# A change to a kernel

A Trainium2 kernel in raw Bass. Each change is traced through the code before it is run; then its result is given, and at the end why.

## The inputs

From the reference program:

~~~python
kernel_name = 'mk_gnn_preln_d4_gnn_r16_ca5f5a'
~~~

The reference program's inputs, by name, type and shape:

~~~text
x: float32 [6250, 128]
src: int32 [206250]
dst: int32 [206250]
edge_attr_10: float32 [206250, 10]
edge_weight: float32 [206250]
L0_gnn_weight: float32 [128, 128]
L0_gnn_bias: float32 [128]
L0_gnn_gamma: float32 [128]
L0_gnn_beta: float32 [128]
L1_gnn_Wq: float32 [128, 128]
L1_gnn_bq: float32 [128]
L1_gnn_Wk: float32 [128, 128]
L1_gnn_bk: float32 [128]
L1_gnn_Wv: float32 [128, 128]
L1_gnn_bv: float32 [128]
L1_gnn_We: float32 [128, 10]
L1_gnn_Wskip: float32 [128, 128]
L1_gnn_bskip: float32 [128]
L1_gnn_gamma: float32 [128]
L1_gnn_beta: float32 [128]
L2_gnn_W: float32 [128, 128]
L2_gnn_b: float32 [128]
L3_gnn_W: float32 [128, 128]
L3_gnn_W_self: float32 [128, 128]
~~~

## The kernel

This version passes the check below. Parts that the changes do not touch are left out, as marked.

~~~python
from contextlib import ExitStack
import concourse.bass as bass
from concourse import mybir
f32, bf16, i32, i16 = mybir.dt.float32, mybir.dt.bfloat16, mybir.dt.int32, mybir.dt.int16
ALU = mybir.AluOpType
ACT = mybir.ActivationFunctionType
AX = mybir.AxisListType
ENG = mybir.EngineType
P = 128
CH = 16
GR = 4
TABLES = 8
MASKED = 1.0e30
NOTHING = 1.0e29
LN_EPS = BN_EPS = 1e-5
def gnn_kernel(nc, x, src, dst, ea, ew, w0, b0, g0, be0, wq, bq, wk, bk, wv, bv, we, wskip, bskip,
               g1, be1, w2, b2, w3, wself, out):
    N, F = x.shape
    E = src.shape[0]
    ED = ea.shape[1]
    assert F == P
    W = (N + P - 1) // P
    NP = W * P
    T = (E + P - 1) // P
    PB = (T + W - 1 + P - 1) // P
    PC = PB * P
    NCH = PC // CH
    assert NCH % 2 == 0
    X1 = 1 + ED
    FX = F + X1
    SCALE = float(F) ** -0.5
    FAR = 1 << 13
    assert FAR >= NP + P
    FULL = N // P
    REST = N - FULL * P
    BLK = [(b, min(4, W - b)) for b in range(0, W, 4)]
    NB = len(BLK)
    QB = [(b, min(3, W - b)) for b in range(0, W, 3)]
    NQ = len(QB)
    assert N % 2 == 0
    FW = N // 2
    FP = T + FW - 1
    NBK = (FP + 63) // 64
    FB = NBK // 2
    assert FB * P == FP and FP == NBK * 64
    FA = (FW + P - 1) // P
    J = 2 * W
    HB = 16
    AK = W + 2
    def dram(name, shape, dt):
        return nc.dram_tensor(name, shape, dt).ap()
    W1 = W + 1
    ROWS = P * W1
    def by_partition(t):
        return t.rearrange("(p w) f -> p w f", p=P)
# ... lines 56 to 67 left out
    with ctx:
        def sb(name, shape, dt=f32):
            return ctx.enter_context(nc.sbuf_tensor(name, shape, dt))
        def sem(name):
            return ctx.enter_context(nc.semaphore(name))
        X = sb("X", [P, W, F])
        NH = max(W * F, CH * FX + CH * P + 13 * P + GR * P // 2)
        NR1 = max((3 * W * FX + 1) // 2, 5 * CH * P, 4 * PC, FB * 2 * P, (3 * W * P + 1) // 2, 2 * TABLES * 4 * P)
        hflat = sb("H", [P, NH])[:, :]
        H = hflat[:, 0:W * F].rearrange("p (w f) -> p w f", f=F)
        HT = sb("HT", [P, max(NP, 2 * P * ED + PC, 2 * PC, 3 * CH * P)])[:, :]
        accflat = sb("ACC", [P, max(W * FX, 2 * PC + FW + 1, 3 * FP // 2)])[:, :]
        ACC = accflat[:, 0:W * FX].rearrange("p (w f) -> p w f", f=FX)
        r1 = sb("R1", [P, NR1])[:, :]
        R2 = sb("R2", [P, 2 * CH * P], f32)
        G = sb("G", [P, CH, FX])
# ... lines 84 to 94 left out
        row = sb("row", [P, 1])
        ident = sb("ident", [P, P])
        ident_b = sb("ident_b", [P, P], bf16)
        ones = sb("ones", [P, P])
        ones_b = sb("ones_b", [P, 1], bf16)
        zeros = sb("zeros", [P, P])
        far = sb("far", [P, P], i32)
        dinv = sb("dinv", [P, W])
# ... lines 103 to 107 left out
        WT = sb("WT", [P, 4, P])
        C = sb("C", [P, FX])
        VX = sb("VX", [P, X1])
        VXT = sb("VXT", [X1, P])
        r2b = R2[:, :].bitcast(bf16)
        def pairs(ap):
            return ap.rearrange("p (b e) -> p b e", e=P)
# ... lines 115 to 188 left out
        h_rem = accflat[:, 0:W * F].rearrange("p (w f) -> p w f", f=F)
        Q3 = r1.bitcast(bf16)[:, 0:3 * W * FX].rearrange("p (t w f) -> p t w f", t=3, w=W)
        QT = accflat[:, 0:NP]
        member = r2b[:, 0:2 * CH * P].rearrange("p (u j e) -> p u j e", u=2, j=CH)
        penalty = r2b[:, 2 * CH * P:4 * CH * P].rearrange("p (u j e) -> p u j e", u=2, j=CH)
        G_att = [G[:, :, :], hflat[:, 0:CH * FX].rearrange("p (j f) -> p j f", f=FX)]
        at = CH * FX
        locrow = hflat[:, at:at + CH * P].bitcast(bf16).rearrange("p (u m) -> p u m", u=2)
        at += CH * P
        masked = hflat[:, at:at + 8 * P].rearrange("p (j e) -> p j e", e=P)
        at += 8 * P
        ET = hflat[:, at:at + 4 * P].rearrange("p (j n) -> p j n", n=P)
        at += 4 * P
        ST = hflat[:, at:at + P].bitcast(bf16)[0:3 * GR, :].rearrange("r (g e) -> r g e", g=2)
# ... lines 203 to 206 left out
        winrow = R2[:, 0:PC // 2].bitcast(i16)
        qrem = R2[:, 0:6 * FX].rearrange("p (i f) -> p i f", f=FX)
        EXT = r1[0:X1, 0:NP]
        FG = (FB + 3) // 4
        ew_rows = [R2[:, b * P:(b + 1) * P] for b in range(2 * CH)]
        ew_rows += [G[:, :, :].rearrange("p j f -> p (j f)")[:, b * P:(b + 1) * P] for b in range(FB - 2 * CH)]
        BW = [o[:, 0:NP].rearrange("p (w c) -> p w c", w=W) for o in (r1, hflat)]
# ... lines 214 to 225 left out
        AGT = hflat[:, 0:NP]
        unordered = sb("unordered", [P, 1], i32)
        junk = sb("junk", [P, 2, FX])
        parts = sb("parts", [P, 2, 3 * GR], bf16)
        rem_s = sb("rem_s", [P, 2, GR])
        picks = sb("picks", [P, GR])
        psum = ctx.enter_context(nc.psum_tensor("psum", [P, 8, 512], f32))
        rows_ps = psum[0:3 * GR, 5, 2 * P:2 * P + P // 2].bitcast(bf16)
        def bank4(b):
            return psum[:, b, :].rearrange("p (k f) -> p k f", f=P)
        def dep(s):
            return psum[:, s // 3, (s % 3) * FX:(s % 3 + 1) * FX]
        s_w = sem("weights_loaded")
        s_wt = sem("weights_transposed")
# ... lines 240 to 360 left out
        TAIL = T * P - E
        assert 0 < TAIL and 0 < REST
        def fills(t, fill, m, end):
            for r0, r1_, c0 in [(T - 1, T, (P - TAIL) * m)] + [(r, min(r + P, end), 0) for r in range(T, end, P)]:
                for c in range(c0, P * m, P):
                    n = min(P, P * m - c)
                    yield t[r0:r1_, c:c + n], fill[0:r1_ - r0, 0:n]
        dst_fills = list(fills(dst_all, far[:, :], 1, PC + 1))
        src_ew_fills = list(fills(src_t, zeros[:, :].bitcast(i32), 1, PC)) + list(fills(ew_t, zeros[:, :], 1, PC))
        attr_fills = list(fills(ea_t, zeros[:, :], ED, PC))
        WEIGHTS = 16 * (7 + 1 + 9 + 3)
        DST_PADS, PADS, ATTR_PADS = 16 * (1 + len(dst_fills)), 16 * (2 + len(src_ew_fills)), 16 * (1 + len(attr_fills))
        def load_windows(eng, first, n):
            return nc.values_load_multi_w_load_instructions(
                win[0:1, bass.ds(first, n)], engines=[eng], min_val=0, max_val=W - 1,
                skip_runtime_bounds_check_because="a count of at most W - 1 boundaries")[1]
        def load_flag(eng):
            return nc.values_load_multi_w_load_instructions(
                unordered[0:1, 0:1], engines=[eng], min_val=0, max_val=P,
                skip_runtime_bounds_check_because="a count of partitions")[1][0]
        LAST = 20
        TURNS = (PC - 54) // 32 + 1
        assert PC >= 64
        def there(i, k):
            return not isinstance(i, int) or 0 <= i + k < PC
        def peeled(i):
            return isinstance(i, int)
        def attention(eng, body):
            for k in range(-4, LAST, 2):
                body(0, k)
            with eng.Fori(0, 32 * (TURNS - 1) + 1, 32) as i:
                for k in range(LAST, LAST + 32, 2):
                    body(i, k)
            for k in range(LAST, PC + LAST - 32 * TURNS, 2):
                body(32 * TURNS, k)
        def two(bank, k, width):
            return psum[:, bank + k // 2 % 2, k % 2 * width:(k % 2 + 1) * width]
        def groups_of(q):
            b, i = q // 4, q % 4
            if not 1 <= b <= NBK:
                return range(0)
            return range(NB * (b - 1) + NB * i // 4, NB * (b - 1) + NB * (i + 1) // 4)
        def loop(eng, body, n, *args, first=0):
            with eng.Fori(first, n - 2 * CH + 1, 2 * CH) as i:
                for u in range(2):
                    body(i, u, *args)
        @block.sync
        def _(sp):
# ... lines 409 to 423 left out
            for part, value in attr_fills:
                sp.dma_start(part, value).then_inc(s_pade, 16)
            sp.dma_start(by_partition(table)[:, W, :], zeros[:, :]).then_inc(s_tab, 16)
            sp.dma_start(agg_d[0][W * P:AK * P, :].rearrange("(k p) f -> p k f", p=P),
                         zeros[:, :].unsqueeze(1).broadcast_to([P, AK - W, F])).then_inc(s_hinit, 16)
            sp.dma_start(agg_d[1].rearrange("(p k) f -> p k f", p=P),
                         zeros[:, :].unsqueeze(1).broadcast_to([P, AK, F])).then_inc(s_hinit, 16)
            sp.wait_ge(s_order, 1)
            sp.dma_start(tile_dst.bitcast(i32), dst_t.rearrange("(b p) e -> p b e", p=P)).then_inc(s_tdst, 16)
# ... lines 433 to 467 left out
            def load_attention(i, u):
                sp.wait_ge(s_mem, i + CH * u + CH)
                rows = loc_p[bass.ds(i + CH * u, CH), :].rearrange("(a j) e -> a (j e)", a=1)
                sp.dma_start(locrow[:, u, :], rows.broadcast_to([P, CH * P])).then_inc(s_lr[u], 2 * CH)
                for h in range(0, CH, CH // 2):
                    sp.wait_ge(s_use, i + CH * u + h + CH // 2)
                    sp.dma_start(G_att[u][:, h:h + CH // 2, F + 1:FX],
                                 ea_p[bass.ds(i + CH * u + h, CH // 2), :].rearrange("j (e a) -> e j a", a=ED)
                                 ).then_inc(s_ea[2 * u + 2 * h // CH], 2 * CH)
# ... lines 477 to 558 left out
            def gather_attrs(k):
                if k == 0:
                    pool.wait_ge(s_pade, ATTR_PADS)
                    pool.wait_ge(s_hsplit, 1)
                if k >= 2:
                    pool.wait_ge(s_eaw[k % 2], 16 * (k // 2))
                tile = bass.IndirectOffsetOnAxis(ap=toff[:, k:k + 1], axis=0)
                pool.indirect_dma_start(out=rows_ea[:, k % 2, :], out_offset=None, in_=ea_t, in_offset=tile).then_inc(s_eag[k % 2], 16)
            def add_nodes(l):
                for b in range(NBK):
                    first = pool.value_load(node0[0:1, b:b + 1], min_val=0, max_val=2 * FW - 2)
                    pool.wait_ge(s_me, l * NBK + b + 1)
                    if l * NBK + b > 0:
                        pool.wait_ge(s_pd, 16 * (l * NBK + b))
                    pool.dma_start(agg_d[l][bass.ds(first, P), :], node_s[:, b % 2, :], accum_op=ALU.add).then_inc(s_pd, 16)
                    if l == 0 and b % 4 == 3 and b // 4 < PB:
                        gather_attrs(b // 4)
# ... lines 576 to 595 left out
        def _(v):
            steps = [0]
            def step(ins):
                steps[0] += 1
                ins.then_inc(s_d, 1)
                v.wait_ge(s_d, steps[0])
            def tt(o, a, b, op):
                return v.tensor_tensor(o, a, b, op)
            def ts(o, a, s1, s2, op0, op1=ALU.bypass):
                return v.tensor_scalar(o, a, s1, s2, op0, op1)
            def reduce(o, a, op=ALU.add):
                return v.tensor_reduce(out=o, in_=a, op=op, axis=AX.X)
# ... lines 608 to 611 left out
            step(v.memset(ones_b[:, :], 1.0))
            step(v.memset(zeros[:, :], 0.0))
            step(v.memset(far[:, :], FAR))
            step(v.memset(att[:, :, :], 0.0))
            step(v.memset(X[:, FULL, :], 0.0))
            step(ts(ident[:, :], iota[:, :], row[:, 0:1], None, ALU.is_equal))
            step(v.tensor_copy(ident_b[:, :], ident[:, :]))
            step(ts(thr, iota[:, 0:K1], 1.0, float(P), ALU.add, ALU.mult))
            step(ts(pair, iota[:, 0:PB], float(P), row[:, 0:1], ALU.mult, ALU.add))
# ... lines 621 to 642 left out
            def placing(done, base, k, m):
                n = [0]
                def do(ins):
                    n[0] += 1
                    ins.then_inc(done, 1)
                    v.wait_ge(done, base + k * m + n[0])
                return do
# ... lines 650 to 759 left out
            PG = (PB + 3) // 4
# ... lines 761 to 812 left out
            def pair_one_hots(q):
                u, at = q % 2, slice(q * HB, (q + 1) * HB)
                if q >= 2:
                    v.wait_ge(s_bm, 2 * q - 2)
                twos = "p (g q) -> p g q"
                tt(hot_s[:, u], sl_c[:, at].rearrange(twos, q=2).unsqueeze(2).broadcast_to([P, HB // 2, P, 2]),
                   ramp.unsqueeze(1).broadcast_to([P, HB // 2, P, 2]), ALU.is_equal)
                tt(hot_v[:, u], val_c[:, at].rearrange(twos, q=2).unsqueeze(2).broadcast_to([P, HB // 2, J, 2]),
                   ramp[:, 0:J, :].unsqueeze(1).broadcast_to([P, HB // 2, J, 2]), ALU.is_equal).then_inc(s_o1, 1)
            def add_parts(l, b):
                n = l * NBK + b
                v.wait_ge(s_ag, n + 1)
                if n >= 2:
                    v.wait_ge(s_mg, n - 1)
                ts(merge_s[:, b % 2, :], iota[:, :], mcol[:, b:b + 1], None, ALU.is_equal)
                reduce(sum_s[:, b % 2, :], psum[:, 4 + b % 2, 0:3 * F].rearrange("p (k f) -> p f k", k=3)).then_inc(s_zr, 1)
# ... lines 829 to 881 left out
            for q, (w0_, n) in enumerate(QB):
                v.wait_ge(s_qh, q + 1)
                high = Q3[:, 0, w0_:w0_ + n, :]
                rem = qrem[:, 3 * (q % 2):3 * (q % 2) + n, :]
                step(tt(rem, psum[:, 4 + q % 2, 0:n * FX].rearrange("p (w f) -> p w f", f=FX), high, ALU.subtract))
                v.sem_inc(s_qs, 1)
                step(v.tensor_copy(Q3[:, 1, w0_:w0_ + n, :], rem))
                step(tt(Q3[:, 2, w0_:w0_ + n, :], rem, Q3[:, 1, w0_:w0_ + n, :], ALU.subtract))
            step(v.memset(accflat[:, 0:W * FX], 0.0))
            v.wait_ge(s_tab, 32)
            v.wait_ge(s_trc, 2 * NB)
# ... lines 893 to 901 left out
            def attention_vector(i, k):
# ... lines 903 to 913 left out
                for j in range(2):
# ... lines 915 to 925 left out
                    if there(i, k - 20):
# ... lines 927 to 933 left out
                        rows = ACC[:, bass.ds(windows[0][(k - 20 + j) % 4], 1), :].rearrange("p a f -> p (a f)")
                        v.scalar_tensor_tensor(rows, rows, corr[:, b:b + 1], two(6, k - 20 + j, FX), ALU.mult,
                                               ALU.add).then_inc(s_acc, 1)
                    g = (k // GR) % 2
# ... lines 938 to 951 left out
                    if there(i, k):
# ... lines 953 to 957 left out
                        if peeled(i) and there(i, k + j - 2):
                            v.wait_ge(s_dot, p + j - 1)
                        v.tensor_tensor_reduce(out=junk[:, j, :], in0=two(0, k + j, FX),
                                               in1=G_att[s // CH][:, s % CH, :], scale=1.0, scalar=0.0, op0=ALU.mult,
                                               op1=ALU.add, accum_out=score[:, s % CH:s % CH + 1]).then_inc(s_dot, 1)
# ... lines 963 to 970 left out
            step(v.reciprocal(den, den))
            step(tt(ACC, ACC, den.unsqueeze(2).broadcast_to([P, W, FX]), ALU.mult))
            v.sem_inc(s_agn, 1)
            batch_norm(1, 2, cols[:, 5:6])
# ... lines 975 to 987 left out
            def add_sources(n):
                w0_, k = BLK[n % NB]
                o = HT[:, w0_ * P:(w0_ + k) * P]
                v.wait_ge(s_tm, n + 1)
                if n < NB:
                    v.tensor_copy(o, psum[:, 5 + n % 3, 0:k * P]).then_inc(s_ta, 1)
                else:
                    v.wait_ge(s_ta, n - NB + 1)
                    tt(o, o, psum[:, 5 + n % 3, 0:k * P], ALU.add).then_inc(s_ta, 1)
            for q in range(4 * NBK + 6):
                u, at = q % 2, slice(q * HB, (q + 1) * HB)
                due = list(groups_of(q - 2))
                twos = "p (g q) -> p g q"
                if q < 4 * NBK:
                    if q >= 2:
                        v.wait_ge(s_wb, 4 * q - 4)
                    tt(hot_s2[:, u], sl_c[:, at].rearrange(twos, q=2).unsqueeze(2).broadcast_to([P, HB // 2, P, 2]),
                       ramp2.unsqueeze(1).broadcast_to([P, HB // 2, P, 2]), ALU.is_equal)
                    if q >= 1:
                        v.wait_ge(s_wo, q)
                    tt(hot_v2, val_c[:, at].rearrange(twos, q=2).unsqueeze(2).broadcast_to([P, HB // 2, J, 2]),
                       ramp2[:, 0:J, :].unsqueeze(1).broadcast_to([P, HB // 2, J, 2]), ALU.is_equal).then_inc(s_hv, 1)
                for n in due[0:1]:
                    add_sources(n)
                for k in range(3):
                    if q < 4 * NBK:
                        if k == 0:
                            v.wait_ge(s_hv, q + 1)
                        ins = tt(hot_w[u][k], hot_v2, w_c[k][:, at].rearrange(twos, q=2).unsqueeze(2).broadcast_to([P, HB // 2, J, 2]),
                                 ALU.mult)
                        if k == 2:
                            ins.then_inc(s_wo, 1)
                    for n in due[k + 1:k + 2]:
                        add_sources(n)
            def add_blocks(use):
                for b, (w0_, n) in enumerate(BLK):
                    v.wait_ge(s_mo, use * NB + b + 1)
                    o = X[:, w0_:w0_ + n, :]
                    tt(o, o, bank4(2 + b % 2)[:, 0:n, :], ALU.add).then_inc(s_moc, 1)
                v.wait_ge(s_moc, (use + 1) * NB)
            add_blocks(3)
            layer_norm(3)
            v.sem_inc(s_h, 1)
            v.wait_ge(s_hhi, 2)
            step(tt(h_rem, H, H3[:, :, 0, :], ALU.subtract))
            step(v.tensor_copy(H3[:, :, 1, :], h_rem))
            step(tt(H3[:, :, 2, :], h_rem, H3[:, :, 1, :], ALU.subtract))
            v.sem_inc(s_hsplit, 1)
            for b in range(NBK):
                add_parts(1, b)
            v.wait_ge(s_sum, 32)
            v.sem_inc(s_z, 1)
            add_blocks(4)
        @block.tensor
        def _(t):
            def mm(o, lhs_t, rhs, start=True, stop=True):
                return nc.tensor.matmul(o, lhs_t, rhs, start=start, stop=stop)
            t.wait_ge(s_w, WEIGHTS)
            t.wait_ge(s_const, 1)
            for k, m in enumerate((1, 2, 3, 4)):
                nc.tensor.transpose(bank4(6)[:, k, :], Wm[:, m, :], ident[:, :])
            nc.tensor.transpose(psum[0:X1, 5, 0:P], VX[:, :], ident[:, :]).then_inc(s_wt, 1)
            t.wait_ge(s_cmp, 1)
            mm(psum[:, 7, 0:1], ones[:, :], order).then_inc(s_cmps, 1)
            t.wait_ge(s_cw, 1)
            t.wait_ge(s_wtc, 1)
            for b in range((W1F + 511) // 512):
                at = slice(512 * b, min(W1F, 512 * b + 512))
                o = psum[:, b, 0:at.stop - at.start]
                mm(o, upper, in_window[:, at], stop=False)
                last_ins = mm(o, ones[:, :], before_window[:, at], start=False)
            last_ins.then_inc(s_cws, 1)
            t.wait_ge(s_cntk, 1)
            mm(psum[:, 7, 0:K1], ones[:, :], cnt_k).then_inc(s_aps, 1)
            t.wait_ge(s_fd, 1)
            for b in range(PB):
                last_ins = mm(psum[:, 6, 0:FA], tile_b[:, b, :], tile_a[:, b, :], start=b == 0, stop=b == PB - 1)
            last_ins.then_inc(s_hs, 1)
            t.wait_ge(s_fd, 2)
            mm(psum[:, 6, P:P + FA], until, hist, stop=False)
            mm(psum[:, 6, P:P + FA], ones[:, :], hist_x, start=False).then_inc(s_hs, 1)
            t.wait_ge(s_fd, 3)
            for a in range(FA):
                last_ins = mm(psum[:, 6, 2 * P:2 * P + FB], bnd_r[:, a, :], bnd_c[:, a, :], start=a == 0, stop=a == FA - 1)
            last_ins.then_inc(s_hs, 1)
            t.wait_ge(s_fd, 4)
            mm(psum[:, 6, 3 * P:3 * P + FB], until, step_at, stop=False)
            mm(psum[:, 6, 3 * P:3 * P + FB], ones[:, :], step_x, start=False).then_inc(s_hs, 1)
            t.wait_ge(s_fd, 6)
            for k in range(4):
                last_ins = mm(psum[:, 7, k * FB:(k + 1) * FB], spread[:, k, :], wof_f)
            last_ins.then_inc(s_hs, 1)
            PG = (PB + 3) // 4
            t.wait_ge(s_loc, 1)
            def to_columns(a, rows):
                for g in range(PG):
                    n = min(4, PB - 4 * g)
                    for j in range(n):
                        last_ins = nc.tensor.transpose(bank4(g)[:, j, :], rows[:, 4 * g + j, :], ident[:, :])
                    last_ins.then_inc(s_pt, 1)
            assert PG <= 4
            t.wait_ge(s_srcf, 1)
            to_columns(0, rows_srcf)
            t.wait_ge(s_ptd, PG)
            t.wait_ge(s_fval, 1)
            for g in range((FB + 3) // 4):
                if g >= 2:
                    t.wait_ge(s_ftv, g - 1)
                    t.wait_ge(s_fts, g - 1)
                for k, rows in enumerate((fine_dst, fine_src)):
                    for j in range(min(4, FB - 4 * g)):
                        last_ins = nc.tensor.transpose(bank4(2 * k + g % 2)[:, j, :], rows[:, 4 * g + j, :], ident[:, :])
                    last_ins.then_inc(s_ft, 1)
            t.wait_ge(s_fval, 2)
            for b in range(NBK):
                last_ins = mm(psum[:, 4, b:b + 1], in_pair[:, 64 * b:64 * b + 64, :].rearrange("p q d -> p (q d)"), ones_b[:, :])
            last_ins.then_inc(s_hs, 1)
            t.wait_ge(s_fval, 3)
            for b in range(NBK):
                last_ins = mm(psum[:, 5, 0:W], node_l[:, b, :], node_w[:, b, :], start=b == 0, stop=b == NBK - 1)
            last_ins.then_inc(s_deg, 1)
            t.wait_ge(s_dg, 1)
            def build(b, u):
                n = 8 * b + u
                if u % 2 == 0:
                    t.wait_ge(s_o1, n // 2 + 1)
                if n >= 2:
                    t.wait_ge(s_ev, n - 1)
                for k in range(8):
                    q = 8 * (u % 2) + k
                    last_ins = mm(psum[:, 2 * (u % 2) + k // 4, k % 4 * P:k % 4 * P + J],
                                  hot_s[:, n // 2 % 2, q // 2, :, q % 2], hot_v[:, n // 2 % 2, q // 2, :, q % 2])
                last_ins.then_inc(s_bm, 1)
            def aggregate(l, b, block, windows):
                for w in windows:
                    last_ins = mm(psum[:, 4 + b % 2, 0:3 * F], block[:, w, :], H3[:, w, :, :].rearrange("p k f -> p (k f)"),
                                  start=w == 0, stop=w == W - 1)
                if w == W - 1:
                    last_ins.then_inc(s_ag, 1)
            def merge(l, b):
                n = l * NBK + b
                t.wait_ge(s_zr, n + 1)
                if n >= 2:
                    t.wait_ge(s_me, n - 1)
                mm(psum[:, 6 + b % 2, 0:F], merge_s[:, b % 2, :], sum_s[:, b % 2, :]).then_inc(s_mg, 1)
            def transposes(use, view, rows=P):
                t.wait_ge(s_trc, use * NB)
                for b, (w0_, n) in enumerate(BLK):
                    if b >= 2:
                        t.wait_ge(s_trc, use * NB + b - 1)
                    for j in range(n):
                        last_ins = nc.tensor.transpose(bank4(b % 2)[0:rows, j, :], view(w0_ + j), ident[:, :])
                    last_ins.then_inc(s_tr, 1)
            def products(use, emit):
                t.wait_ge(s_moc, use * NB)
                for b, (w0_, n) in enumerate(BLK):
                    if b >= 2:
                        t.wait_ge(s_moc, use * NB + b - 1)
                    emit(2 + b % 2, w0_, n).then_inc(s_mo, 1)
            def transposes_back(l):
                t.wait_ge(s_bn, l + 1)
                for b, (w0_, n) in enumerate(BLK):
                    if b >= 2:
                        t.wait_ge(s_btc, l * NB + b - 1)
                    for j in range(n):
                        w = w0_ + j
                        m = min(P, N - w * P)
                        last_ins = nc.tensor.transpose(bank4(4 + b % 2)[0:m, j, :], HT[:, w * P:w * P + m], ident[:, :])
                    last_ins.then_inc(s_bt, 1)
            for b in range(NBK + 2):
                for u in range(8):
                    if b < NBK:
                        build(b, u)
                    if 1 <= b <= NBK and u >= 1:
                        if u == 1:
                            t.wait_ge(s_ev, 8 * b)
                            if b == 1:
                                t.wait_ge(s_hsplit, 1)
                            if b >= 3:
                                t.wait_ge(s_zr, b - 2)
                        aggregate(0, b - 1, adj[:, (b - 1) % 2], range(7 * (u - 1), 7 * u))
                    if u == 4 and b >= 2:
                        merge(0, b - 2)
            t.sem_inc(s_use, 32)
            t.wait_ge(s_z, 1)
            transposes(0, lambda w: ACC[:, w, 0:F])
            t.wait_ge(s_trc, NB)
            products(0, lambda bank, w, n: mm(psum[:, bank, 0:n * P], Wm[:, 0, :], HT[:, w * P:(w + n) * P]))
            transposes_back(0)
            t.wait_ge(s_h, 2)
            t.wait_ge(s_btc, NB)
            transposes(1, lambda w: H[:, w, :])
            t.wait_ge(s_trc, 2 * NB)
            products(1, lambda bank, w, n: mm(psum[:, bank, 0:n * P], WT[:, 0, :], HT[:, w * P:(w + n) * P]))
            t.wait_ge(s_moc, 2 * NB)
            for q, (w0_, n) in enumerate(QB):
                if q >= 2:
                    t.wait_ge(s_qs, q - 1)
                for j in range(n):
                    last_ins = mm(psum[:, 4 + q % 2, j * FX:(j + 1) * FX], QT[:, (w0_ + j) * P:(w0_ + j + 1) * P], C[:, :])
                last_ins.then_inc(s_q, 1)
            t.wait_ge(s_att, 1)
            score = att[:, 0, :]
            windows = [None]
            def attention_tensor(i, k):
                p = i + k
                if there(i, k - 18):
                    t.wait_ge(s_etc, p - 16)
                    if there(i, k - 22):
                        t.wait_ge(s_acc, p - 20)
                    for s in ((k - 18) % 32, (k - 18) % 32 + 1):
                        mm(two(6, s, FX), ET[:, s % 4, :], G_att[s // CH][:, s % CH, :]).then_inc(s_use, 1)
                if k % GR == 2 and there(i, k - 10):
                    t.wait_ge(s_stc, p - 6)
                if there(i, k - 16):
                    t.wait_ge(s_exp, p - 14)
                    if peeled(i) and there(i, k - 20):
                        t.wait_ge(s_etc, p - 18)
                    for q in (k - 16, k - 15):
                        nc.tensor.transpose(two(4, q, P), masked[:, q % 8, :], ident[:, :]).then_inc(s_et, 1)
                if k % GR == 0 and there(i, k - 8):
                    t.wait_ge(s_slo, p - 4)
                    if peeled(i) and there(i, k - 18):
                        t.wait_ge(s_etc, p - 16)
                    nc.tensor.transpose(rows_ps, parts[:, k // GR % 2, :], ident_b[:, :]).then_inc(s_str, GR)
                if there(i, k - 2):
                    t.wait_ge(s_dot, p)
                if there(i, k - 10):
                    if peeled(i) and there(i, k - 14):
                        t.wait_ge(s_min, p - 12)
                    for q in (k - 10, k - 9):
                        mm(two(2, q, P), pick[:, q % GR, :], ST[:, q // GR % 2, :]).then_inc(s_row, 1)
                if there(i, k + 2):
                    s0 = (k + 2) % 32
                    if k == LAST:
                        windows[0] = load_windows(ENG.PE, p, 4)
                    if s0 % CH == 0:
                        t.wait_ge(s_mem, 32 + p + 2 + CH)
                    for s in (s0, s0 + 1):
                        for part in range(3):
                            ins = mm(two(0, s, FX), member[:, s // CH, s % CH, :],
                                     Q3[:, part, bass.ds(windows[0][s % 4], 1), :].rearrange("p a f -> p (a f)"),
                                     start=part == 0, stop=part == 2)
                        ins.then_inc(s_qe, 1)
                if k % 4 == 0 and there(i, k + 4):
                    windows[0] = load_windows(ENG.PE, p + 4, 4)
            attention(t, attention_tensor)
            t.wait_ge(s_agn, 1)
            transposes(2, lambda w: ACC[:, w, 0:F])
            transposes(3, lambda w: ACC[:, w, F:FX], rows=X1)
            t.wait_ge(s_trc, 4 * NB)
            def attention_out(bank, w, n):
                nodes = slice(w * P, (w + n) * P)
                o = psum[:, bank, 0:n * P]
                mm(o, WT[:, 1, :], AGT[:, nodes], stop=False)
                mm(o, VXT[:, :], EXT[:, nodes], start=False, stop=False)
                return mm(o, WT[:, 2, :], HT[:, nodes], start=False)
            products(2, attention_out)
            transposes_back(1)
            t.wait_ge(s_h, 3)
            t.wait_ge(s_btc, 2 * NB)
            t.wait_ge(s_frow, 32 * FB)
            for g in range(FG):
                if g >= 2:
                    t.wait_ge(s_ftv, FG + g - 1)
                for j in range(min(4, FB - 4 * g)):
                    last_ins = nc.tensor.transpose(bank4(6 + g % 2)[:, j, :], ew_rows[4 * g + j], ident[:, :])
                last_ins.then_inc(s_ft, 1)
            def build_weighted(n):
                if n % 4 == 0:
                    t.wait_ge(s_wo, n // 4 + 1)
                if n >= 3:
                    t.wait_ge(s_we, n - 2)
                u = n // 4 % 2
                for k in range(4):
                    q = 4 * (n % 4) + k
                    for part in range(3):
                        last_ins = mm(psum[:, n % 3, k * P:k * P + J], hot_s2[:, u, q // 2, :, q % 2],
                                      hot_w[u][part][:, q // 2, :, q % 2], start=part == 0, stop=part == 2)
                last_ins.then_inc(s_wb, 1)
            def turn(n):
                w0_, k = BLK[n % NB]
                b = n // NB
                if n % NB == 0:
                    t.wait_ge(s_we, 16 * b + 16)
                if n >= 2:
                    t.wait_ge(s_te, n - 1)
                for j in range(k):
                    last_ins = nc.tensor.transpose(bank4(3 + n % 2)[:, j, :], BW[b % 2][:, w0_ + j, :], ident[:, :])
                last_ins.then_inc(s_tt, 1)
            def send(n):
                w0_, k = BLK[n % NB]
                b = n // NB
                if n % NB == 0:
                    t.wait_ge(s_hx[b % 2], 16 * (b // 2 + 1))
                t.wait_ge(s_te, n + 1)
                if n >= 3:
                    t.wait_ge(s_ta, n - 2)
                mm(psum[:, 5 + n % 3, 0:k * P], h_node[:, b % 2, :], by_node[:, n % 3, 0:k * P]).then_inc(s_tm, 1)
            t.wait_ge(s_ftv, 2 * FG)
            for q in range(4 * NBK + 4):
                due = list(groups_of(q))
                for h in range(4):
                    if q < 4 * NBK:
                        build_weighted(4 * q + h)
                    for n in due[h:h + 1]:
                        turn(n)
                        if n > 0:
                            send(n - 1)
            send(NB * NBK - 1)
            t.wait_ge(s_ta, NB * NBK)
            def scattered_out(bank, w, n):
                for j in range(n):
                    o = bank4(bank)[:, j, :]
                    mm(o, HT[:, (w + j) * P:(w + j + 1) * P], WT[:, 3, :], stop=False)
                    ins = mm(o, ones[0:1, :], b2row[:, :], start=False)
                return ins
            products(3, scattered_out)
            t.wait_ge(s_hsplit, 2)
            for b in range(NBK + 1):
                if b < NBK:
                    t.wait_ge(s_al[b % 3], 16 * (b // 3 + 1))
                    if b >= 2:
                        t.wait_ge(s_zr, NBK + b - 1)
                    aggregate(1, b, adj3[b % 3], range(0, 28))
                if b >= 1:
                    merge(1, b - 1)
                if b < NBK:
                    aggregate(1, b, adj3[b % 3], range(28, W))
            t.wait_ge(s_z, 2)
            transposes(4, lambda w: ACC[:, w, 0:F])
            transposes(5, lambda w: H[:, w, :])
            t.wait_ge(s_trc, 6 * NB)
            def plain_out(bank, w, n):
                for j in range(n):
                    o = bank4(bank)[:, j, :]
                    mm(o, HT[:, (w + j) * P:(w + j + 1) * P], Wm[:, 5, :], stop=False)
                    ins = mm(o, H3T[:, (w + j) * P:(w + j + 1) * P], Wm[:, 6, :], start=False)
                return ins
            products(4, plain_out)
        @block.scalar
        def _(act):
            def activation(o, a, f, **kw):
                return nc.scalar.activation(o, a, f, **kw)
            for k, m in enumerate((w0, wq, wv, wskip, w2, w3, wself)):
                act.dma_start(Wm[:, k, :], m).then_inc(s_w, 16)
            act.dma_start(C[:, 0:F], wk).then_inc(s_w, 16)
            for o, m in ((C[:, F:F + 1], bk), (VX[:, 0:1], bv), (cols[:, 0:1], b0), (cols[:, 1:2], g0),
                         (cols[:, 2:3], be0), (cols[:, 3:4], bq), (cols[:, 4:5], bskip), (cols[:, 5:6], g1),
                         (cols[:, 6:7], be1)):
                act.dma_start(o, m.rearrange("(p a) -> p a", a=1)).then_inc(s_w, 16)
            act.dma_start(C[:, F + 1:FX], we).then_inc(s_w, 16)
            act.dma_start(VX[:, 1:X1], we).then_inc(s_w, 16)
            act.dma_start(b2row[:, :], b2.rearrange("(a n) -> a n", a=1)).then_inc(s_w, 16)
            act.wait_ge(s_w, WEIGHTS)
            act.wait_ge(s_wt, 1)
            activation(cols[:, 7:8], cols[:, 3:4], ACT.Copy, scale=-SCALE)
            activation(VXT[:, :], psum[0:X1, 5, 0:P], ACT.Copy)
            activation(WT[:, :, :], bank4(6), ACT.Copy).then_inc(s_wtc, 1)
            def layer_norm(l):
                act.wait_ge(s_lnc, l + 1)
                activation(HT[:, 0:NP], hflat[:, 0:NP], ACT.Square).then_inc(s_lnq, 1)
                act.wait_ge(s_lnv, l + 1)
                activation(lns[:, 2, :], lns[:, 1, :], ACT.Sqrt).then_inc(s_lns, 1)
            layer_norm(0)
            for g in range((FB + 3) // 4):
                n = min(4, FB - 4 * g)
                act.wait_ge(s_ft, 2 * g + 2)
                activation(sl_c[:, 4 * g * P:(4 * g + n) * P], psum[:, 2 + g % 2, 0:n * P], ACT.Copy).then_inc(s_fts, 1)
            act.wait_ge(s_dg, 1)
            activation(dinv[:, :], dinv[:, :], ACT.Sqrt).then_inc(s_dgr, 1)
            def copy_nodes(l, b):
                n = l * NBK + b
                act.wait_ge(s_mg, n + 1)
                if n >= 2:
                    act.wait_ge(s_pd, 16 * (n - 1))
                activation(node_s[:, b % 2, :], psum[:, 6 + b % 2, 0:F], ACT.Copy).then_inc(s_me, 1)
            act.wait_ge(s_h, 1)
            activation(H3[:, :, 0, :], H, ACT.Copy).then_inc(s_hhi, 1)
            for b in range(NBK + 2):
                for u in range(8):
                    if b < NBK:
                        if u == 0 and b >= 2:
                            act.wait_ge(s_ag, b - 1)
                            act.wait_ge(s_ast[b % 2], 16 * (b // 2))
                        act.wait_ge(s_bm, 8 * b + u + 1)
                        units = psum[:, 2 * (u % 2):2 * (u % 2) + 2, :].rearrange("p b (q c) -> p (b q) c", c=P)[:, :, 0:J]
                        activation(adj[:, b % 2, :, 16 * u:16 * u + 16].rearrange("p w (q d) -> p w q d", d=2),
                                   units.rearrange("p q (d w) -> p w q d", d=2), ACT.Copy).then_inc(s_ev, 1)
                    if u == 5 and b >= 2:
                        copy_nodes(0, b - 2)
            def copy_blocks(use, o, rows=P):
                for b, (w0_, n) in enumerate(BLK):
                    act.wait_ge(s_tr, use * NB + b + 1)
                    activation(o[:, w0_ * P:(w0_ + n) * P], psum[0:rows, b % 2, 0:n * P], ACT.Copy).then_inc(s_trc, 1)
            def use_products(use, o, func, bias, scale=1.0):
                for b, (w0_, n) in enumerate(BLK):
                    act.wait_ge(s_mo, use * NB + b + 1)
                    activation(o[:, w0_ * P:(w0_ + n) * P], psum[:, 2 + b % 2, 0:n * P], func, bias=bias, scale=scale).then_inc(s_moc, 1)
            def batch_norm(l, func, beta, scratch):
                act.wait_ge(s_bnc, l + 1)
                activation(scratch[:, 0:N], HT[:, 0:N], ACT.Square, accum_out=bns[:, 2:3]).then_inc(s_bnq, 1)
                act.wait_ge(s_bnv, l + 1)
                activation(bns[:, 3:4], bns[:, 3:4], ACT.Sqrt).then_inc(s_bns, 1)
                act.wait_ge(s_bna, l + 1)
                activation(HT[:, 0:N], HT[:, 0:N], func, bias=beta, scale=bns[:, 4:5]).then_inc(s_bn, 1)
            copy_blocks(0, HT)
            use_products(0, HT, ACT.Identity, cols[:, 0:1])
            for u in range(2):
                act.wait_ge(s_eaw[u], 16 * len(range(u, PB, 2)))
            batch_norm(0, ACT.Relu, cols[:, 2:3], hflat)
            layer_norm(1)
            copy_blocks(1, HT)
            use_products(1, QT, ACT.Identity, cols[:, 7:8], -SCALE)
            for q, (w0_, n) in enumerate(QB):
                act.wait_ge(s_q, q + 1)
                activation(Q3[:, 0, w0_:w0_ + n, :], psum[:, 4 + q % 2, 0:n * FX].rearrange("p (w f) -> p w f", f=FX),
                           ACT.Copy).then_inc(s_qh, 1)
            act.wait_ge(s_att, 1)
            score, oldm, newm, corr = (att[:, k, :] for k in range(4))
            def attention_scalar(i, k):
                p = i + k
                g = (k // GR) % 2
                if k % GR == 0 and there(i, k - 4):
                    s = (k - 4) % CH
                    act.wait_ge(s_dot, p)
                    activation(parts[:, 1 - g, 0:GR], score[:, s:s + GR], ACT.Copy).then_inc(s_shi, GR)
                if k % GR == 2 and there(i, k - 6):
                    act.wait_ge(s_srem, p - 2)
                    activation(parts[:, 1 - g, GR:2 * GR], rem_s[:, 1 - g, :], ACT.Copy).then_inc(s_smid, GR)
                if there(i, k - 16):
                    act.wait_ge(s_et, p - 14)
                    if peeled(i) and there(i, k - 20):
                        act.wait_ge(s_use, 32 + p - 18)
                    o = (k - 16) % 4
                    activation(ET[:, o:o + 2, :], bank4(4 + (k - 16) // 2 % 2)[:, 0:2, :], ACT.Copy).then_inc(s_etc, 2)
                if k % GR == 0 and there(i, k - 8):
                    act.wait_ge(s_str, p - 4)
                    if peeled(i) and there(i, k - 14):
# ... lines 1427 to 1449 left out
            def copy_weighted(n):
                act.wait_ge(s_wb, n + 1)
                b, u = n // 16, n % 16
                if u == 0 and b >= 2:
                    act.wait_ge(s_tt, NB * (b - 1))
                units = bank4(n % 3)[:, :, 0:J]
                activation(BW[b % 2][:, :, 8 * u:8 * u + 8].rearrange("p w (q d) -> p w q d", d=2),
                           units.rearrange("p q (d w) -> p w q d", d=2), ACT.Copy).then_inc(s_we, 1)
            def copy_turned(n):
                k = BLK[n % NB][1]
                act.wait_ge(s_tt, n + 1)
                if n >= 3:
                    act.wait_ge(s_tm, n - 2)
                activation(by_node[:, n % 3, 0:k * P], psum[:, 3 + n % 2, 0:k * P], ACT.Copy).then_inc(s_te, 1)
# ... lines 1464 to 1477 left out
_INS = ["x", "src", "dst", "edge_attr_10", "edge_weight", "L0_gnn_weight", "L0_gnn_bias", "L0_gnn_gamma",
# ... lines 1479 to 1481 left out
def kernel(**inputs):
# ... lines 1483 to 1488 left out
    for name in _INS:
        a = _np.ascontiguousarray(inputs[name])
        arrays[f"in_{name}_dram"] = a
        args.append(nc.dram_tensor(f"in_{name}_dram", a.shape, _mybir.dt.from_np(a.dtype), kind="ExternalInput").ap())
    shape = inputs["x"].shape
    args.append(nc.dram_tensor("out_0_dram", shape, _mybir.dt.float32, kind="ExternalOutput").ap())
# ... lines 1495 to 1498 left out
~~~

## The check

Each version is built for the chip and then run in the instruction-level simulator with its race detector on. The run must end, and the outputs must be finite and agree with the reference within bounds. A version can fail by a data race, a semaphore race, a deadlock, NaN or inf, wrong values, a read of memory that it has not written, or a refusal by the build. The simulator fills memory that was never written with NaN and refuses most reads of bytes that still belong to an earlier tile.

## Change 1, to the kernel above

~~~diff
--- before.py
+++ after.py
@@ -1189,8 +1189,13 @@
             t.wait_ge(s_att, 1)
             score = att[:, 0, :]
             windows = [None]
+            idle = zeros[:, :].bitcast(bf16)
+            def keep_busy():
+                for _ in range(2):
+                    mm(psum[:, 2, 2 * P:4 * P], ident_b[:, :], idle)
             def attention_tensor(i, k):
                 p = i + k
+                keep_busy()
                 if there(i, k - 18):
                     t.wait_ge(s_etc, p - 16)
                     if there(i, k - 22):
@@ -1199,6 +1204,7 @@
                         mm(two(6, s, FX), ET[:, s % 4, :], G_att[s // CH][:, s % CH, :]).then_inc(s_use, 1)
                 if k % GR == 2 and there(i, k - 10):
                     t.wait_ge(s_stc, p - 6)
+                keep_busy()
                 if there(i, k - 16):
                     t.wait_ge(s_exp, p - 14)
                     if peeled(i) and there(i, k - 20):
@@ -1210,6 +1216,7 @@
                     if peeled(i) and there(i, k - 18):
                         t.wait_ge(s_etc, p - 16)
                     nc.tensor.transpose(rows_ps, parts[:, k // GR % 2, :], ident_b[:, :]).then_inc(s_str, GR)
+                keep_busy()
                 if there(i, k - 2):
                     t.wait_ge(s_dot, p)
                 if there(i, k - 10):
@@ -1217,6 +1224,7 @@
                         t.wait_ge(s_min, p - 12)
                     for q in (k - 10, k - 9):
                         mm(two(2, q, P), pick[:, q % GR, :], ST[:, q // GR % 2, :]).then_inc(s_row, 1)
+                keep_busy()
                 if there(i, k + 2):
                     s0 = (k + 2) % 32
                     if k == LAST:
~~~

### Trace

1. Hunks in order.
- Hunk 1 adds `idle = zeros[:, :].bitcast(bf16)` and `keep_busy()`. The latter issues two matmuls into `psum[:, 2, 2 * P:4 * P]` (bank 2, fp32 columns 256 to 511, all 128 partitions), reading `ident_b` and `zeros`. The first call stands at the top of `attention_tensor`.
- Hunk 2 adds a call after the `s_stc` wait.
- Hunk 3 adds a call after the `rows_ps` transpose and before the `s_dot` wait.
- Hunk 4 adds a call after the `two(2, q, P)` matmuls that increment `s_row`.
- No semaphore, wait or SBUF allocation is added.

2. Operand legality. `zeros` is `[P, P]` fp32, so the bf16 view is `[128, 256]`. `ident_b` is `[128, 128]` bf16. The output is 128 partitions by 256 fp32 columns, 1024 bytes at byte offset 1024 of a 2048-byte bank. That is one bank and at most 512 columns. Both operands are bf16 in SBUF. The build has no visible ground to refuse.

3. Are the operands written first? `step(v.memset(zeros[:, :], 0.0))` and `step(v.tensor_copy(ident_b[:, :], ident[:, :]))` stand in the vector setup, and the tensor queue opens with `t.wait_ge(s_const, 1)`. The increment of `s_const` is not printed. The passing code transposes with `ident` after that same wait, and `ident` and `ident_b` are set up in adjacent steps. By the time of attention the queue has also passed `t.wait_ge(s_att, 1)`. No printed line writes either buffer later, and zero bits read as bf16 are 0.0, so the product is finite.

4. Do the filler bytes overlap live data? `two(2, q, P)` is `psum[:, 2 + q // 2 % 2, q % 2 * 128 : ...]`, so it fills columns 0 to 255 of banks 2 and 3. The filler takes 256 to 511 of bank 2. The bytes are disjoint, so no row value is overwritten.

5. Does the filler's `start=True` damage an accumulation? It clears the written-bits of bank 2 over all quadrants. The row matmuls there use the defaults `start=True, stop=True`, one matmul each, so nothing accumulates across the filler. The three-part accumulation goes to `two(0, s, FX)`, banks 0 and 1. Values survive.

6. Earlier users of bank 2: `products(1, ...)` writes banks 2 and 3, and ACT reads them in `use_products(1, QT, ...)`. `t.wait_ge(s_moc, 2 * NB)` comes before the QB loop, so all those reads are done before the first filler. After the loop, `products(2, ...)` is on the same queue and overwrites with start; matmuls complete in program order.

7. Who reads bank 2 during attention? The row results must be consumed by VectorE or ScalarE, since DMA and GpSimd cannot touch PSUM. The reading lines are left out (attention_vector, partly attention_scalar). The printed protocol shows the handoff: the matmul increments `s_row`, and `t.wait_ge(s_min, p - 12)` guards reuse of the bank.

8. First trips by hand, `i = 0`.
- k = -4 to 8: `there(i, k - 10)` is false, no row is in bank 2, and fillers meet no reader.
- k = 10: q = 0, 1, bank 2 + 0 = 2. The matmuls bring `s_row` to 2. The hunk 4 call then issues two matmuls into bank 2 with no wait between.
- Question: does anything hold the reader until those fillers end? The fillers carry no increment, and `s_row` = 2 is already met when the second row matmul completes. Nothing printed holds them apart in the other direction either: no wait stands between `s_row` and the filler.
- k = 12: the first three calls run before `t.wait_ge(s_dot, p)`. Their preceding wait candidates, `s_stc` and `s_exp`, concern edges not reached or other stages; rows 0 and 1 may still be under read. `s_min` is first required at k = 14 with p - 12 = 2, after three further calls there.

9. Middle and last trips. In the loop at k = 22, q = 12, 13 gives 12 // 2 % 2 = 0, bank 2, and the fourth call again follows `s_row` directly. The `s_min` wait is peeled only, so it is absent there. Every fourth k repeats this; the final peeled steps do the same until rows run out.

10. Is disjointness of columns enough? The Trainium skill's PSUM page says a TensorE write and another engine's access to one bank and quadrant collide even at disjoint columns, and asks for guarding by bank. The kernel does so elsewhere: `rows_ps` sits in bank 5 at columns from 256, beside `two(4, q, P)`, and `t.wait_ge(s_etc, p - 16)` is placed before its transpose although the bytes differ. The filler in bank 2 has no such wait. The suspicion stands.

11. Weighing. Operands, values, accumulation and counts are sound, and no wait changes, so no deadlock arises. The fault is an unordered TensorE write to bank 2 against the reader of the row results, by the printed lines first at k = 10. The forecast is a data race by PSUM bank conflict; a pass would need the check to compare bytes only.

Verdict before the run: it fails with a data race (chance of passing: 10 in 100).

### Result

The version failed with a data race.

~~~text
PsumBankConflict: PSUM bank conflict (core 0): DVE READ(psum) and the earlier PE WRITE(psum) both use PSUM bank 2, partitions 0-31, and nothing orders them: the earlier instruction is PE instruction #9088 and engine DVE is only synchronized with PE instructions through #9069.
Prior Instruction I-23806 :  PE Matmult out=[dt.float32@psum_set+1280:[[4096, 128], [1, 256]]] in=[dt.bfloat16@zeros_set:[[256, 128], [1, 256]], dt.bfloat16@ident_b_set:[[128, 128], [1, 128]]] start_tensor_calc=True stop_tensor_calc=True tile_size=(128, 128) tile_position=(0, 0) 
Current Instruction I-5937 : DVE TENSOR_TENSOR_REDUCE_ADD_MIN out=[dt.float32@H_set+4272:[[6272, 128], [1, 128]], dt.float32@att_set+32:[[80, 128], [1, 1]]] in=[dt.float32@psum_set+1024:[[4096, 128], [1, 128]], dt.bfloat16@R2_set+4096:[[8192, 128], [1, 128]], dt.float32@att_set+16:[[80, 128], [1, 1]], 1] isa_opcode=174 verify=True op_name=TENSOR_TENSOR_REDUCE_ADD_MIN rd1_en=True subdim=0 shape=CustomDveShape.TTSS imm2=0.0 row=2 perf_max=0 stateful=False 
~~~

## Trying a fix

Steps 8 and 10 found it: filler #9088 writes bank 2 at byte 1280, after #9069, the last PE instruction ordered before the DVE read at byte 1024. Every attention bank is used, so each filler needs its bank's reader-done wait before it and that bank's producer behind it.

~~~diff
--- before.py
+++ after.py
@@ -1191,23 +1191,23 @@
             windows = [None]
             idle = zeros[:, :].bitcast(bf16)
-            def keep_busy():
+            def keep_busy(bank, s):
                 for _ in range(2):
-                    mm(psum[:, 2, 2 * P:4 * P], ident_b[:, :], idle)
+                    mm(psum[:, bank + s // 2 % 2, 2 * P:4 * P], ident_b[:, :], idle)
             def attention_tensor(i, k):
                 p = i + k
-                keep_busy()
                 if there(i, k - 18):
                     t.wait_ge(s_etc, p - 16)
                     if there(i, k - 22):
                         t.wait_ge(s_acc, p - 20)
+                    keep_busy(6, k - 18)
                     for s in ((k - 18) % 32, (k - 18) % 32 + 1):
                         mm(two(6, s, FX), ET[:, s % 4, :], G_att[s // CH][:, s % CH, :]).then_inc(s_use, 1)
                 if k % GR == 2 and there(i, k - 10):
                     t.wait_ge(s_stc, p - 6)
-                keep_busy()
                 if there(i, k - 16):
                     t.wait_ge(s_exp, p - 14)
                     if peeled(i) and there(i, k - 20):
                         t.wait_ge(s_etc, p - 18)
+                    keep_busy(4, k - 16)
                     for q in (k - 16, k - 15):
                         nc.tensor.transpose(two(4, q, P), masked[:, q % 8, :], ident[:, :]).then_inc(s_et, 1)
@@ -1217,7 +1217,7 @@
                         t.wait_ge(s_etc, p - 16)
                     nc.tensor.transpose(rows_ps, parts[:, k // GR % 2, :], ident_b[:, :]).then_inc(s_str, GR)
-                keep_busy()
                 if there(i, k - 2):
                     t.wait_ge(s_dot, p)
+                keep_busy(0, k + 2)
                 if there(i, k - 10):
                     if peeled(i) and there(i, k - 14):
@@ -1225,5 +1225,5 @@
                     for q in (k - 10, k - 9):
                         mm(two(2, q, P), pick[:, q % GR, :], ST[:, q // GR % 2, :]).then_inc(s_row, 1)
-                keep_busy()
+                keep_busy(0, k + 2)
                 if there(i, k + 2):
                     s0 = (k + 2) % 32
~~~

The fillers now follow the `s_acc`, `s_exp` with `s_etc`, or `s_dot` guard of the bank they enter, and precede its next producer on the same queue. Their columns may overlap old results, but those are consumed, and the producers restart with `start=True`. No count changes. The remaining risk is a bank reader in left-out lines or an edge trip; the existing producers already depend on the same guards, so a pass is likely. Chance of passing: 88 in 100.

The patched version passed the check.

The run confirms that the patched version passes, though it was not run on a chip, and no hunk was tested alone. It cures the fault. The cause's "at byte 1280" and "at byte 1024" are false: both numbers count fp32 elements, so the bytes are 5120 and 4096. The forecast's "now follow" a guard fails on edge trips, such as k = -4, with no `s_dot` wait. In bank 5 the fillers also overwrite `rows_ps`; what guards its reader is the `s_stc` wait ahead of them, which the forecast does not name and whose increment is in left-out lines. Given up: fillers ahead of the waits that the first three calls now follow, and the first two calls where their stage is off.

## Why change 1 failed

The deciding rule, from the Trainium skill's PSUM page, is to order by bank × quadrant, not by bytes. Before the change, the printed row matmuls were the tensor queue's only writes to banks 2 and 3 during attention, in step with their reader.

A chip is at risk too: the page measured `PSUM_COLLISION` and wrong read data for overlapping TensorE writes and VectorE reads at disjoint columns. This kernel on a chip: not run.

The trace in hindsight. The forecast was right. Steps 8 and 10 decided it, and both hold on that point. Some details are off, and the verdict rests on none of them. In step 3 the tensor queue opens with `t.wait_ge(s_w, WEIGHTS)`, and the `s_const` wait comes next. Step 8 leaves out `t.wait_ge(s_slo, p - 4)`, the one wait that does run before the third call at k = 12. Step 7 inferred the reader because the lines of `attention_vector` that read the rows are left out; the message settles it as DVE. Step 3 rested on an unprinted `s_const` increment, which the message does not address. No second fault was claimed, and the patched version showed none.

To carry over. When filler matmuls are added into spare columns of a PSUM bank, check by bank and quadrant that each one is ordered against the bank's readers on both sides, for example by placing it after the wait for the last reader and before the matmul whose increment releases the next one.
